# A change to a kernel

A Trainium2 kernel in raw Bass. Each change is traced through the code before it is run; then its result is given, and at the end why.

## The inputs

The reference program's inputs, by name, type and shape:

~~~text
x: float32 [8, 256, 256]
ctx_1024: float32 [8, 120, 256]
L0_attn_Wq: float32 [256, 1024]
L0_attn_Wk: float32 [256, 1024]
L0_attn_Wv: float32 [256, 1024]
L0_attn_Wo: float32 [1024, 256]
L0_attn_bo: float32 [256]
L0_xattn_Wq: float32 [256, 256]
L0_xattn_Wk: float32 [256, 256]
L0_xattn_Wv: float32 [256, 256]
L0_xattn_gru_wih: float32 [768, 256]
L0_xattn_gru_whh: float32 [768, 256]
L0_xattn_gru_bih: float32 [768]
L0_xattn_gru_bhh: float32 [768]
L0_xattn_slot_norm_w: float32 [256]
L0_xattn_input_norm_w: float32 [256]
L0_ffn_gate_w: float32 [256, 8]
L0_ffn_gate_b: float32 [8]
L0_ffn_sh_w1: float32 [256, 1024]
L0_ffn_sh_b1: float32 [1024]
L0_ffn_sh_w2: float32 [1024, 256]
L0_ffn_sh_b2: float32 [256]
L0_ffn_ew1: float32 [8, 256, 1024]
L0_ffn_eb1: float32 [8, 1024]
L0_ffn_ew2: float32 [8, 1024, 256]
L0_ffn_eb2: float32 [8, 256]
~~~

## The kernel

This version passes the check below. Parts that the changes do not touch are left out, as marked.

~~~python
import itertools
from contextlib import ExitStack
import concourse.bass as bass
from concourse import mybir
F32 = mybir.dt.float32
F16 = mybir.dt.float16
BF16 = mybir.dt.bfloat16
U32 = mybir.dt.uint32
I32 = mybir.dt.int32
ALU = mybir.AluOpType
ACT = mybir.ActivationFunctionType
AX = mybir.AxisListType.X
# ... lines 13 to 26 left out
def decoder_layer(nc, a, out):
    PE, SC, VE, PO, SY = nc.tensor, nc.scalar, nc.vector, nc.gpsimd, nc.sync
    NB, S, D = a["x"].shape
    M = a["ctx_1024"].shape[1]
    INNER = a["L0_attn_Wq"].shape[1]
    HD = 64
    E, _, I = a["L0_ffn_ew1"].shape
    T = NB * S
    NT, DC, IC = T // P, D // P, I // P
    PAIRS = INNER // P
    ITEMS = NB * PAIRS
# ... lines 38 to 48 left out
    with top:
# ... lines 50 to 122 left out
        ctxt = part(slots_flat, 0, NB * D).rearrange("p (b n) -> p b n", b=NB)
# ... lines 124 to 142 left out
        kq = [sb(held, f"kq{i}", [P, DC, NB * M], F16) for i in range(2)]
        b_tz = sb(held, "b_tz", [P, 6])
        snw = sb(held, "snw", [P, DC])
        ssc = sb(held, "ssc", [P, NB])
        rc = sb(held, "rc", [P, NB])
# ... lines 148 to 154 left out
        pnT = part(wst[3], 0, DC * NB * M).rearrange("p (c n) -> p c n", c=DC)
        vw = [w[:, :, :, :].rearrange("p c k n -> p (c k n)").rearrange("p (b n) -> p b n", b=NB) for w in wqkv]
# ... lines 157 to 159 left out
        half = NB * M // 2
        TURNS, CONTEXTS, FOLDS, KEYS = 6, 10, 14, 18
        SHARES_MADE = KEYS + 2 * (NG - 1)
        VW_SHARES = 2 * NB
        VW_EARLY = 5
        def prep_tensor(n):
# ... lines 166 to 177 left out
            elif n < CONTEXTS:
                ch, k = (n - TURNS) // 2, (n - TURNS) % 2
                if n == TURNS:
                    PE.wait_ge(c_scaled, NB)
                for at in range(NB // 2):
                    mm = PE.transpose(bank[:, at * M:at * M + M], ctxt[0:M, k * NB // 2 + at, ch * P:ch * P + P],
# ... lines 184 to 260 left out
        def context_mean():
            VE.wait_ge(c_sq, NB)
            VE.tensor_scalar(ssc[0:M, :], ssc[0:M, :], 1.0 / D, RMS_EPS, ALU.mult, ALU.add).then_inc(c_eps, 1)
        def context_root():
            PO.wait_ge(c_eps, 1)
            PO.tensor_tensor(rc[0:M, :], ssc[0:M, :], powh[0:M, 0:NB], ALU.pow).then_inc(c_rms, 1)
        def context_scale(b):
            VE.wait_ge(c_rms, 1)
            VE.tensor_scalar(ctxt[0:M, b, :], ctxt[0:M, b, :], rc[0:M, b:b + 1], None, ALU.mult).then_inc(c_scaled, 1)
        def vw_bank(i):
            return 6 if i == 0 else i - 1 if i < VW_EARLY else i % 4
        def vw_tensor(i):
            b, k = i // 2, i % 2
            before = [q for q in range(i) if vw_bank(q) == vw_bank(i)]
            if before:
                PE.wait_ge(vw_lo, before[-1] + 1)
            elif i == 0:
                PE.wait_ge(h_out, SHARES_MADE - KEYS)
            elif i == 1:
                PE.wait_ge(qk_out, 2 * ITEMS)
            elif i == 2:
                PE.wait_ge(v_out, ITEMS // 2)
            else:
                PE.wait_ge(masked, 4 * ITEMS)
            for r in range(DC):
                mm = PE.matmul(ps[0:M, vw_bank(i), 0:3 * P], pnT[:, r, b * M:(b + 1) * M],
                               wb[:, r, k * 3 * P:(k + 1) * 3 * P], start=r == 0, stop=r == DC - 1)
            mm.then_inc(vw_mm, 1)
        def vw_part(i, h):
            return vw[h][0:M, i // 2, i % 2 * 3 * P:(i % 2 + 1) * 3 * P]
        def vw_high(i):
            SC.wait_ge(vw_mm, i + 1)
            SC.mul(vw_part(i, 0), ps[0:M, vw_bank(i), 0:3 * P], WS).then_inc(vw_hi, 1)
        def vw_low(i):
            VE.wait_ge(vw_hi, i + 1)
            VE.scalar_tensor_tensor(vw_part(i, 1), ps[0:M, vw_bank(i), 0:3 * P], WS, vw_part(i, 0), ALU.mult,
                                    ALU.subtract).then_inc(vw_lo, 1)
        with ExitStack() as c:
            wo = [sb(c, f"wo{i}", [P, PAIRS, D], F16) for i in range(2)]
            bo = sb(c, "bo", [P, D])
            zrow = sb(c, "zrow", [P, D])
            qk = [sb(c, f"qk{i}", [P, 2, S]) for i in range(2)]
            v_sb = [sb(c, f"v{i}", [P, S // P, 2, P]) for i in range(2)]
            prob = [sb(c, f"prob{i}", [P, 2, 384]) for i in range(3)]
            pT = sb(c, "pT", [P, 2, 384])
            oT = [sb(c, f"oT{i}", [P, PAIRS, S], F16) for i in range(2)]
            nmx, den, rden = ([sb(c, f"{k}{u}", [P, 2, 2]) for u in range(2)] for k in ("nmx", "den", "rden"))
            bst = sb(c, "bst", [P, 2, 6])
            mv = sb(c, "mv", [P, 2, 2])
            ve = sb(c, "ve", [P, 2])
            rstd = sb(c, "rstd", [P, 2])
            warm = sb(c, "warm", [P, 1])
            bo_in = sem("bo_in")
            w_in = [sem(f"w_in{i}") for i in range(4)]
            x_in = [sem(f"x_in{i}") for i in range(3)]
            w_rest, w_hi, w_lo, bo_added = sem("w_rest"), sem("w_hi"), sem("w_lo"), sem("bo_added")
            x_turned, x_hi, x_lo = sem("x_turned"), sem("x_hi"), sem("x_lo")
            qk_mm, v_mm, s_mm, p_turned, o_mm, y_mm = (
                sem(k) for k in ("qk_mm", "v_mm", "s_mm", "p_turned", "o_mm", "y_mm"))
            qk_out, v_out, masked, exped = (sem(k) for k in ("qk_out", "v_out", "masked", "exped"))
            recip, normed, pT_out, o_hi, o_lo = (
                sem(k) for k in ("recip", "normed", "pT_out", "o_hi", "o_lo"))
            y_added, y_stat, y_rstd, y_out = (sem(k) for k in ("y_added", "y_stat", "y_rstd", "y_out"))
            nc.all_engine_barrier()
            FIRST, LAST = -2, ITEMS + 2
            X_EARLY = 2
            SHARES = PAIRS // 2
            WQ, WK, WV, WO = range(4)
            FIRST_COLS = INNER // 2
            CUTS = ((WQ, 0), (WK, 0), (WV, 0), (WQ, 1), (WK, 1), (WV, 1), (WO, 0), (WO, 1), (WO, 2), (WO, 3))
            HIGH_AT = {-2: (3,), -1: (4,), 0: (5,), 2: (6,), 3: (7,), 5: (8,), 7: (9,)}
            LOW_AT = {-1: (3,), 0: (4,), 1: (5,), 2: (6,), 3: (7,), 5: (8,), 7: (9,)}
            def weight_part(t, n, h):
                if n == WO:
                    return t[:, 2 * h:2 * h + 2, :]
                return t[:, :, h * FIRST_COLS:(h + 1) * FIRST_COLS]
            def query_tile(t):
                return slice(0, P) if t == 0 else slice(P, 3 * P)
            def output_share(j):
                m = j - 4
                return (m // PAIRS, m % PAIRS) if m >= 0 and m % 2 == 0 else None
            def batch_ending(j):
# ... lines 343 to 349 stand in the diff
                n = (j - 16) // 2
                return n if j % 2 == 0 and 0 <= n < SHARES_MADE else None
            def attention_sync():
                xv = a["x"].rearrange("b (t p) d -> p (b t) d", p=P)
                wv = {k: a[f"L0_attn_W{k}"].rearrange("(c p) n -> p c n", p=P) for k in "qkv"}
                into = [w[:, :].rearrange("p (c n) -> p c n", c=DC) for w in wst]
                SY.dma_start(xs[:, 0:2, :], xv[:, 0:2, :]).then_inc(x_in[0], 16)
                SY.dma_start(into[WQ][:, :, 0:FIRST_COLS], wv["q"][:, :, 0:FIRST_COLS]).then_inc(w_in[WQ], 16)
                SY.dma_start(into[WV][:, :, 0:FIRST_COLS], wv["v"][:, :, 0:FIRST_COLS]).then_inc(w_in[WV], 16)
                for n, k in ((WQ, "q"), (WK, "k"), (WV, "v")):
                    SY.dma_start(into[n][:, :, FIRST_COLS:INNER], wv[k][:, :, FIRST_COLS:INNER]).then_inc(w_rest, 16)
                SY.dma_start(wst[WO][:, :].rearrange("p (s n) -> p s n", s=PAIRS),
                             a["L0_attn_Wo"].rearrange("(s p) n -> p s n", p=P)).then_inc(w_in[WO], 16)
                bo_row = a["L0_attn_bo"].rearrange("(o d) -> o d", o=1)
                SY.dma_start(bo[:, :], bo_row.broadcast_to((P, D))).then_inc(bo_in, 16)
                SY.dma_start(xs[:, 4:NT, :], xv[:, 4:NT, :]).then_inc(x_in[2], 16)
                context_loads()
                SY.wait_ge(const_fill, 5)
                for rows in (rows_x, back_y):
                    SY.dma_start(rows[0:P, :], zrow[:, :]).then_inc(zeroed, 16)
            def attention_loads():
                xv = a["x"].rearrange("b (t p) d -> p (b t) d", p=P)
                wv = {k: a[f"L0_attn_W{k}"].rearrange("(c p) n -> p c n", p=P) for k in "qkv"}
                into = [w[:, :].rearrange("p (c n) -> p c n", c=DC) for w in wst]
                SC.dma_start(into[WK][:, :, 0:FIRST_COLS], wv["k"][:, :, 0:FIRST_COLS]).then_inc(w_in[WK], 16)
                SC.dma_start(xs[:, 2:4, :], xv[:, 2:4, :]).then_inc(x_in[1], 16)
                SC.wait_ge(const_fill, 4)
                SC.activation(warm[:, :], powh[:, 0:1], ACT.Exp)
            def attention_pool():
                def normalise(m):
                    PO.wait_ge(recip, m + 1)
                    for h in range(2):
                        for t in range(2):
                            r = query_tile(t)
                            PO.tensor_scalar(prob[m % 3][:, h, r], prob[m % 3][:, h, r], rden[m % 2][:, h, t:t + 1],
                                             1.0, ALU.mult, ALU.mult).then_inc(normed, 1)
                def add_bias(b):
                    PO.wait_ge(x_turned, b + 1)
                    PO.wait_ge(bo_in, 16)
                    rows = xs[:, 2 * b:2 * b + 2, :]
                    PO.tensor_tensor(rows, rows, bo[:, :].unsqueeze(1).broadcast_to((P, 2, D)),
                                     ALU.add).then_inc(bo_added, 1)
                def root(b):
                    PO.wait_ge(y_stat, 5 * (b + 1))
                    PO.tensor_tensor(rstd[:, :], ve[:, :], powh[:, 0:2], ALU.pow).then_inc(y_rstd, 1)
                for j in range(FIRST, LAST + 1):
                    if j % PAIRS == 1 and j // PAIRS < NB:
                        add_bias(j // PAIRS)
                    if 0 <= j < ITEMS:
                        normalise(j)
                    if batch_ending(j - 1) is not None:
                        root(batch_ending(j - 1))
                    if j == 17:
                        context_root()
                root(NB - 1)
                PO.wait_ge(zeroed, 32)
            def attention_tensor():
                def turn_inputs(b):
                    PE.wait_ge(x_in[min(b, 2)], 16)
                    bank = input_bank(b)
                    shares = (b - X_EARLY) * PAIRS // 2 - 5
                    if shares > 0:
                        PE.wait_ge(xw_out, shares)
                    for ch in range(DC):
                        for t in range(S // P):
                            tr = PE.transpose(ps[:, bank, ch * S + t * P:ch * S + t * P + P],
                                              xs[:, 2 * b + t, ch * P:ch * P + P], ident[:, :])
                    tr.then_inc(x_turned, 1)
                def turn_prob(m):
                    PE.wait_ge(normed, 4 * (m + 1))
                    if m >= 1:
                        PE.wait_ge(o_hi, m)
                        PE.wait_ge(o_lo, m)
                    for h in range(2):
                        for blk in range(3):
                            mm = PE.transpose(ps[:, 4 + h, blk * P:blk * P + P],
                                              prob[m % 3][:, h, blk * P:blk * P + P], ident[:, :])
                    mm.then_inc(p_turned, 1)
                def project_qk(n):
                    b, cols = n // PAIRS, slice(n % PAIRS * P, n % PAIRS * P + P)
                    if n >= 1:
                        PE.wait_ge(qk_out, 2 * n)
                    if n % PAIRS == 0:
                        PE.wait_ge(x_hi, b + 1)
                        PE.wait_ge(x_lo, b + 1)
                    for k in range(2):
                        if n == 0:
                            PE.wait_ge(w_lo, k + 1)
                        if n == PAIRS // 2:
                            PE.wait_ge(w_lo, k + 4)
                        w = [[wqkv[h][:, ch, k, cols] for h in range(2)] for ch in range(DC)]
                        x = [[batch_xT(h, b)[:, ch, :] for h in range(2)] for ch in range(DC)]
                        mm = split_matmuls(PE, ps[:, 0, k * S:(k + 1) * S], list(zip(w, x)))
                    mm.then_inc(qk_mm, 1)
                def scores(m):
                    PE.wait_ge(qk_out, 2 * (m + 1))
                    if m >= 1:
                        PE.wait_ge(masked, 4 * m)
                    for t in range(2):
                        for h in range(2):
                            r = slice(HD * h, HD * h + HD)
                            mm = PE.matmul(ps[:, 2 + h, query_tile(t)], qk[m % 2][r, 0, t * P:t * P + P],
                                           qk[m % 2][r, 1, 0:(t + 1) * P], start=True, stop=True)
                    mm.then_inc(s_mm, 1)
                def weigh_values(m):
                    PE.wait_ge(pT_out, 2 * (m + 1))
                    PE.wait_ge(v_out, m // 2 + 1)
                    for t, key, at in ((0, 0, 0), (1, 0, P), (1, 1, 2 * P)):
                        for h in range(2):
                            r = slice(HD * h, HD * h + HD)
                            mm = PE.matmul(ps[r, 4 + t, 384:512], v_sb[m // 2 % 2][:, key, m % 2, r],
                                           pT[:, h, at:at + P], start=key == 0, stop=key == t, skip_group_check=True)
                    mm.then_inc(o_mm, 1)
                def project_v(n):
                    b, cols = n // PAIRS, slice(n % PAIRS * P, n % PAIRS * P + 2 * P)
                    if n == 0:
                        PE.wait_ge(w_lo, 3)
                    else:
                        PE.wait_ge(v_out, n // 2)
                    if n == PAIRS // 2:
                        PE.wait_ge(w_lo, 6)
                    for t in range(S // P):
                        x = [[batch_xT(h, b)[:, ch, t * P:t * P + P] for h in range(2)] for ch in range(DC)]
                        w = [[wqkv[h][:, ch, 2, cols] for h in range(2)] for ch in range(DC)]
                        mm = split_matmuls(PE, ps[:, 1, t * 2 * P:(t + 1) * 2 * P], list(zip(x, w)))
                    mm.then_inc(v_mm, 1)
                def output_projection(b, slot):
                    PE.wait_ge(o_lo, b * PAIRS + slot + 2)
                    PE.wait_ge(o_hi, b * PAIRS + slot + 2)
                    if b == 0:
                        PE.wait_ge(w_lo, 7 + slot // 2)
                    if b == 0 and slot == 0:
                        PE.wait_ge(x_hi, 1)
                        PE.wait_ge(x_lo, 1)
                    elif b >= 1 and slot == 0:
                        PE.wait_ge(y_added, b)
                    for t in range(2):
                        o = [[oT[h][:, s, t * P:t * P + P] for h in range(2)] for s in (slot, slot + 1)]
                        w = [[wo[h][:, s, :] for h in range(2)] for s in (slot, slot + 1)]
                        mm = split_matmuls(PE, ps[:, 7, t * D:t * D + D], list(zip(o, w)), first=slot == 0 and t == 0,
                                           last=slot == PAIRS - 2, skip_group_check=True)
                    mm.then_inc(y_mm, 1)
                PE.wait_ge(const_cut, 1)
                for b in range(X_EARLY):
                    turn_inputs(b)
                for j in range(FIRST, LAST + 1):
                    if 0 <= j - 1 < ITEMS:
                        turn_prob(j - 1)
                    if 0 <= j + 1 < ITEMS:
# ... lines 499 to 508 stand in the diff
                        vw_tensor(0)
                    if output_share(j) is not None:
                        output_projection(*output_share(j))
                    if share_at(j) is not None:
                        turned = min(X_EARLY + (j + 2) // PAIRS, NB)
                        PE.wait_ge(x_hi, turned)
                        PE.wait_ge(x_lo, turned)
                        prep_tensor(share_at(j))
                    if batch_turned(j) is not None:
                        PE.wait_ge(x_hi, batch_turned(j))
                        PE.wait_ge(x_lo, batch_turned(j))
                        turn_inputs(batch_turned(j))
                for i in range(2, VW_EARLY):
                    vw_tensor(i)
            def attention_scalar():
                def inputs_high(b):
                    SC.wait_ge(x_turned, b + 1)
                    bank = input_bank(b)
                    SC.copy(batch_xT(0, b),
                            ps[:, bank, :].rearrange("p (c t) -> p c t", c=DC)).then_inc(x_hi, 1)
                def weight_high(i):
                    n, h = CUTS[i]
                    if n == WO or h == 0:
                        SC.wait_ge(w_in[n], 16)
                    else:
                        SC.wait_ge(w_rest, 48)
                    hi = wqkv[0][:, :, n, :] if n < 3 else wo[0][:, :, :]
                    src = wst[n][:, :].rearrange("p (c n) -> p c n", c=DC if n < 3 else PAIRS)
                    SC.mul(weight_part(hi, n, h), weight_part(src, n, h), WS).then_inc(w_hi, 1)
                def exponentials(m, h):
                    u = m % 2
                    SC.wait_ge(masked, 4 * m + 2 * (h + 1))
                    if h == 0 and m >= 2:
                        SC.wait_ge(recip, m - 1)
                    for t in range(2):
                        p = prob[m % 3][:, h, query_tile(t)]
                        SC.activation(p, p, ACT.Exp, bias=nmx[u][:, h, t:t + 1], scale=-1.0,
                                      accum_out=den[u][:, h, t:t + 1]).then_inc(exped, 1)
                def queries_and_keys(n):
                    SC.wait_ge(qk_mm, n + 1)
                    if n >= 2:
                        SC.wait_ge(s_mm, n - 1)
                    SC.mul(qk[n % 2][:, 0, :], ps[:, 0, 0:S], SCALE / WS).then_inc(qk_out, 1)
                    SC.mul(qk[n % 2][:, 1, :], ps[:, 0, S:2 * S], 1 / WS).then_inc(qk_out, 1)
                def probs_turned(m):
                    SC.wait_ge(p_turned, m + 1)
                    if m >= 1:
                        SC.wait_ge(o_mm, m)
                    SC.copy(pT[:, 1, :], ps[:, 5, 0:384]).then_inc(pT_out, 1)
                def heads_high(m):
                    slot, b = m % PAIRS, m // PAIRS
                    SC.wait_ge(o_mm, m + 1)
                    if b >= 1:
                        SC.wait_ge(y_mm, (b - 1) * SHARES + slot // 2 + 1)
                    SC.copy(oT[0][:, slot, :].rearrange("p (t q) -> p t q", t=2),
                            ps[:, 4:6, 384:512]).then_inc(o_hi, 1)
                inputs_high(0)
                weight_high(0)
                weight_high(1)
                inputs_high(1)
                weight_high(2)
# ... lines 570 to 580 stand in the diff
                        weight_high(i)
                    if 8 <= j < 8 + NB:
                        context_squares(j - 8)
                    share = share_at(j - 1)
                    if share is not None and share >= KEYS:
                        prep_scalar(share, 6)
                    if batch_turned(j) is not None:
                        inputs_high(batch_turned(j))
                    if j == ITEMS:
                        vw_high(0)
                        vw_high(1)
                for i in range(2, VW_EARLY):
                    vw_high(i)
            def attention_vector():
                def inputs_low(b):
                    VE.wait_ge(x_hi, b + 1)
                    bank = input_bank(b)
                    VE.tensor_tensor(batch_xT(1, b),
                                     ps[:, bank, :].rearrange("p (c t) -> p c t", c=DC),
                                     batch_xT(0, b), ALU.subtract).then_inc(x_lo, 1)
                def weight_low(i):
                    n, h = CUTS[i]
                    VE.wait_ge(w_hi, i + 1)
                    hi, lo = ((w[:, :, n, :] for w in wqkv) if n < 3 else (w[:, :, :] for w in wo))
                    src = wst[n][:, :].rearrange("p (c n) -> p c n", c=DC if n < 3 else PAIRS)
                    VE.scalar_tensor_tensor(weight_part(lo, n, h), weight_part(src, n, h), WS, weight_part(hi, n, h),
                                            ALU.mult, ALU.subtract).then_inc(w_lo, 1)
                def masks(m, h):
                    if h == 0:
                        VE.wait_ge(s_mm, m + 1)
                        if m >= 2:
                            VE.wait_ge(exped, 4 * (m - 1))
                        if m >= 3:
                            VE.wait_ge(p_turned, m - 2)
                    for t in range(2):
                        r = query_tile(t)
                        VE.tensor_tensor_reduce(prob[m % 3][:, h, r], ps[:, 2 + h, r], mask[:, r], -1.0, HIGHEST,
                                                ALU.add, ALU.min, nmx[m % 2][:, h, t:t + 1]).then_inc(masked, 1)
                def reciprocals(m):
                    VE.wait_ge(exped, 4 * (m + 1))
                    if m >= 2:
                        VE.wait_ge(normed, 4 * (m - 1))
                    VE.reciprocal(rden[m % 2][:, :, :], den[m % 2][:, :, :]).then_inc(recip, 1)
                def probs_turned(m):
                    VE.wait_ge(p_turned, m + 1)
                    if m >= 1:
                        VE.wait_ge(o_mm, m)
                    VE.tensor_copy(pT[:, 0, :], ps[:, 4, 0:384]).then_inc(pT_out, 1)
                def heads_low(m):
                    slot, b = m % PAIRS, m // PAIRS
                    hi, lo = (oT[i][:, slot, :].rearrange("p (t q) -> p t q", t=2) for i in range(2))
                    VE.wait_ge(o_hi, m + 1)
                    VE.tensor_tensor(lo, ps[:, 4:6, 384:512], hi, ALU.subtract).then_inc(o_lo, 1)
                def values_out(n):
                    VE.wait_ge(v_mm, n // 2 + 1)
                    if n >= 4:
                        VE.wait_ge(o_mm, n - 2)
                    VE.tensor_scalar(v_sb[n // 2 % 2][:, :, :, :],
                                     ps[:, 1, :].rearrange("p (t m n) -> p t m n", t=2, m=2), 1 / WS,
                                     None, ALU.mult).then_inc(v_out, 1)
                def add_projection(b):
                    rows = xs[:, 2 * b:2 * b + 2, :]
                    VE.wait_ge(bo_added, b + 1)
                    VE.wait_ge(y_mm, SHARES * (b + 1))
                    VE.scalar_tensor_tensor(rows, ps[:, 7, :].rearrange("p (t n) -> p t n", n=D), 1 / WS, rows, ALU.mult,
                                            ALU.add).then_inc(y_added, 1)
                    VE.wait_ge(y_added, b + 1)
                    for t in range(2):
                        VE.bn_stats(bst[:, t, :], xs[:, 2 * b + t, :]).then_inc(y_stat, 1)
                    VE.wait_ge(y_stat, 5 * b + 2)
                    if b >= 1:
                        VE.wait_ge(y_out, 2 * b)
                    for t in range(2):
                        VE.bn_aggr(mv[:, t, :], bst[:, t, :]).then_inc(y_stat, 1)
                    VE.wait_ge(y_stat, 5 * b + 4)
                    VE.tensor_scalar(ve[:, :].unsqueeze(2), mv[:, :, 1:2], LN_EPS, None,
                                     ALU.add).then_inc(y_stat, 1)
                def first_norm(b):
                    VE.wait_ge(y_rstd, b + 1)
                    for t in range(2):
                        row = xs[:, 2 * b + t, :]
                        VE.tensor_scalar(row, row, mv[:, t, 0:1], rstd[:, t:t + 1], ALU.subtract,
                                         ALU.mult).then_inc(y_out, 1)
                inputs_low(0)
                weight_low(0)
                weight_low(1)
                inputs_low(1)
                weight_low(2)
                VE.wait_ge(const_cut, 3)
                for j in range(FIRST, LAST + 1):
                    if 0 <= j - 1 < ITEMS:
                        probs_turned(j - 1)
                    if 0 <= j < ITEMS:
# ... lines 674 to 688 stand in the diff
                        first_norm(batch_ending(j - 2))
                    for i in LOW_AT.get(j, ()):
                        weight_low(i)
                    if j == 9:
                        constants_half()
                    if j == 10:
                        context_biases()
                    if j == 16:
                        context_mean()
                    if 18 <= j < 18 + NB:
                        context_scale(j - 18)
                    if batch_turned(j) is not None:
                        inputs_low(batch_turned(j))
                    if j in (ITEMS, ITEMS + 1):
                        vw_low(j - ITEMS)
                add_projection(NB - 1)
                vw_low(2)
                vw_low(3)
                first_norm(NB - 1)
            attention_sync()
            attention_loads()
            constants_pool()
            attention_scalar()
            constants_vector()
            attention_vector()
            attention_tensor()
            attention_pool()
            nc.all_engine_barrier()
        gate_in, gate_cut = sem("gate_in"), sem("gate_cut")
        tri_made, id_made, x_stored = sem("tri_made"), sem("id_made"), sem("x_stored")
        n_back, n_sum, n_stat, n_rstd, n_norm = (sem(k) for k in ("n_back", "n_sum", "n_stat", "n_rstd", "n_norm"))
        NSTAT = 2 * TG + 1
        n_forth, n_hi, n_lo, gate_mm, gate_out = (
            sem(k) for k in ("n_forth", "n_hi", "n_lo", "gate_mm", "gate_out"))
        s_out, r_line, hot_mm = sem("s_out"), sem("r_line"), sem("hot_mm")
        p_in = [sem(f"p_in{k}") for k in range(7)]
        b_in = sem("b_in")
        p_hi, p_lo = sem("p_hi"), sem("p_lo")
        tri, earlier, lg = (mask[:, k * P:(k + 1) * P] for k in range(3))
        lg = lg.rearrange("p (t e) -> p t e", e=E)
        SHARED_PIECES = 4
        NUMBERED = 58
        LATE = 4 * E - 8
        LAST_PIECE = SHARED_PIECES + 4 * E - 1
        def norm_pair(g):
            return 4 + 2 * (g % 2)
        def norm_back(g):
            PE.wait_ge(s_out, 2 * (STEPS - NG + g + 1))
            if g >= 2:
                PE.wait_ge(gate_out, g - 1)
            for t in range(TG):
                for ch in range(DC):
                    at = (t % 2) * D + ch * P
                    tr = PE.transpose(ps[:, norm_pair(g) + t // 2, at:at + P], slots[:, g, ch, t * P:t * P + P],
                                      ident[:, :])
            tr.then_inc(n_back, 1)
        def norm_sum(g):
            rows = xs[:, g * TG:(g + 1) * TG, :]
            VE.wait_ge(n_back, g + 1)
            VE.tensor_tensor(rows, ps[:, norm_pair(g):norm_pair(g) + 2, :].rearrange("p b (t d) -> p (b t) d", d=D),
                             rows, ALU.add).then_inc(n_sum, 1)
            VE.wait_ge(n_sum, g + 1)
            for t in range(TG):
                VE.bn_stats(st2[g % 2][:, t, :], xs[:, g * TG + t, :]).then_inc(n_stat, 1)
            VE.wait_ge(n_stat, NSTAT * g + TG)
            if g >= 2:
                VE.wait_ge(n_norm, TG * (g - 1))
            for t in range(TG):
                VE.bn_aggr(mv2[g % 2][:, t, :], st2[g % 2][:, t, :]).then_inc(n_stat, 1)
            VE.wait_ge(n_stat, NSTAT * g + 2 * TG)
            VE.tensor_scalar(ve2[g % 2][:, :].unsqueeze(2), mv2[g % 2][:, :, 1:2], LN_EPS, None,
                             ALU.add).then_inc(n_stat, 1)
        def norm_root(g):
            PO.wait_ge(n_stat, NSTAT * (g + 1))
            if g >= 2:
                PO.wait_ge(n_norm, TG * (g - 1))
            PO.tensor_tensor(rs2[g % 2][:, :], ve2[g % 2][:, :], powh[:, 0:TG], ALU.pow).then_inc(n_rstd, 1)
        def norm_scale(g):
            VE.wait_ge(n_rstd, g + 1)
            for t in range(TG):
# ... lines 769 to 1367 left out
        with ExitStack() as c:
# ... lines 1369 to 1848 left out
            def experts_scalar():
                def turned(i):
# ... lines 1851 to 1871 left out
                turned(0)
                turned(1)
                front(0)
                turned(2)
                front(1)
                for i in range(NTILE):
                    if i + 3 < NTILE:
                        turned(i + 3)
# ... lines 1880 to 1884 left out
            def experts_vector():
                def turned(i):
# ... lines 1887 to 1919 left out
                turned(0)
                turned(1)
                shared_out(NG - 1)
                for i in range(2):
                    biased(i, expert[i])
                    hidden_low(i)
                    if i == 0:
                        turned(2)
                        shared_base(NG - 1)
                for i in range(NTILE):
                    if i + 3 < NTILE:
                        turned(i + 3)
# ... lines 1932 to 2023 left out
~~~

## The check

Each version is built for the chip and then run in the instruction-level simulator with its race detector on. The run must end, and the outputs must be finite and agree with the reference within bounds. A version can fail by a data race, a semaphore race, a deadlock, NaN or inf, wrong values, a read of memory that it has not written, or a refusal by the build. The simulator fills memory that was never written with NaN and refuses most reads of bytes that still belong to an earlier tile.

## Change 1, to the kernel above

~~~diff
--- before.py
+++ after.py
@@ -343,7 +343,7 @@
                 share = output_share(j)
                 return share[0] if share is not None and share[1] == PAIRS - 2 else None
             def batch_turned(j):
-                return j // PAIRS + X_EARLY if j % PAIRS == 5 and j // PAIRS + X_EARLY < NB else None
+                return j // PAIRS + X_EARLY if j % PAIRS == 4 and j // PAIRS + X_EARLY < NB else None
             def input_bank(b):
                 return 7 if b == 0 else 6
             def share_at(j):
@@ -499,10 +499,10 @@
                         scores(j + 1)
                     if j == ITEMS:
                         vw_tensor(1)
+                    if j + 2 < ITEMS:
+                        project_qk(j + 2)
                     if 0 <= j - 1 < ITEMS:
                         weigh_values(j - 1)
-                    if j + 2 < ITEMS:
-                        project_qk(j + 2)
                     if j + 1 < ITEMS and j % 2 == 1:
                         project_v(j + 1)
                     if j == ITEMS - 1:
@@ -570,11 +570,12 @@
                 for j in range(FIRST, LAST + 1):
                     if 0 <= j - 1 < ITEMS:
                         probs_turned(j - 1)
-                        heads_high(j - 1)
                     if 0 <= j + 1 < ITEMS:
                         exponentials(j + 1, 0)
                     if j + 2 < ITEMS:
                         queries_and_keys(j + 2)
+                    if 0 <= j - 1 < ITEMS:
+                        heads_high(j - 1)
                     if 0 <= j + 1 < ITEMS:
                         exponentials(j + 1, 1)
                     for i in HIGH_AT.get(j, ()):
@@ -674,15 +675,14 @@
                         reciprocals(j)
                     if 0 <= j + 1 < ITEMS:
                         masks(j + 1, 0)
-                    if 0 <= j - 1 < ITEMS:
-                        heads_low(j - 1)
-                    if 0 <= j + 1 < ITEMS:
                         masks(j + 1, 1)
                     if 0 <= j < ITEMS and j % 2 == 0:
                         values_out(j)
                     share = share_at(j - 1)
                     if share is not None and share < KEYS:
                         prep_vector(share)
+                    if 0 <= j - 1 < ITEMS:
+                        heads_low(j - 1)
                     if batch_ending(j - 1) is not None:
                         add_projection(batch_ending(j - 1))
                     if batch_ending(j - 2) is not None:
~~~

### Trace

1. Hunks in order:
- `batch_turned(j)`: residue 5 becomes 4. This moves `turn_inputs`, `inputs_high` and `inputs_low` for b >= 2 one item earlier (bank 6 through `input_bank`, `batch_xT`, x_turned, x_hi, x_lo, xw_out).
- PE loop: `project_qk(j + 2)` (bank 0, qk_mm) goes before `weigh_values(j - 1)` (banks 4 and 5, o_mm).
- SC loop: `heads_high(j - 1)` (banks 4 and 5, oT[0], o_hi) goes after `queries_and_keys(j + 2)`.
- VE loop: `heads_low(j - 1)` (banks 4 and 5, oT[1], o_lo) goes after both masks, `values_out` and `prep_vector`.

2. Sizes. `CUTS` has four WO parts of two slots each, so PAIRS = 8. One bank holds DC*S = 512 columns. Shares below KEYS = 18 reach j = 16+34 = 50 in a loop that ends at ITEMS+2, so NB is at least 6. Batch 4 therefore exists in any case.

3. Trips of `batch_turned`. Before: j = 5, 13, 21 for b = 2, 3, 4. After: j = 4, 12, 20. In `turn_inputs`, `shares = (b - X_EARLY) * PAIRS // 2 - 5` gives -5, -1, 3 for b = 2, 3, 4. So b = 2 and 3 have no xw_out wait, and no share has been issued by j = 12. Bank 6 is covered there by `PE.wait_ge(x_hi, batch_turned(j))` and the x_lo twin: at j = 4 both ask for 2, made by `inputs_high(1)` and `inputs_low(1)` before the loops. These two trips close.

4. Trip j = 20, b = 4, on PE. `share_at(20)` is (20-16)/2 = 2, so `prep_tensor(2)` is issued just before the turn. Then x_hi and x_lo are asked for 4, which the j = 12 trip made. Then `turn_inputs(4)` runs `PE.wait_ge(xw_out, 3)`. Question: who makes the third xw_out? Shares 0 and 1 came from j = 16 and 18, share 2 from j = 20.

5. Evacuation of share 2. VE runs `share = share_at(j - 1)` and `prep_vector(share)` for share < KEYS, so share 2 is evacuated at j = 21. SC's branch takes only `share >= KEYS`. At j = 20 VE has `share_at(19)`, which is None. When VE arrives at the end of trip 20, only shares 0 and 1 have been handled.

6. End of trip 20 on the other engines. SC runs `inputs_high(4)`, waiting `x_turned >= 5`. That increment comes from PE's `turn_inputs(4)`, held at xw_out >= 3. VE runs `inputs_low(4)`, waiting `x_hi >= 5`, which comes from SC's held `inputs_high(4)`. VE's `prep_vector(2)` lies behind that wait in program order. The cycle is PE -> VE trip 21 -> SC -> PE. PO increments none of x_turned or x_hi in its printed body.

7. Does xw_out rise once per share? The bodies of `prep_tensor` and `prep_vector` are left out. The formula fits one per share exactly: for j = 8q+5, shares issued are 4q-5, and the wait asks for 4q-5 (q = 2 gives 3). In the old order `prep_vector(2)` at VE trip 21 preceded `inputs_low(4)` of the same trip, so the wait was just satisfiable. Had two shares been enough to reach 3, the wait would no longer guard share 2, whose bank would be open to overwriting. The exact fit makes one increment the strong reading.

8. Hunk 2, could PE and SC cross? At trip j, `project_qk(j + 2)` waits `qk_out >= 2(j+2)`, made by `queries_and_keys(j + 1)` in SC trip j-1. At j = 10 that is 24 from item 11. `weigh_values(9)` waits pT_out 20, made by SC and VE `probs_turned(9)` at the head of trip 10. No back edge appears.

9. Hunk 3 at j = 10: `queries_and_keys(12)` waits qk_mm 13, and PE issues `project_qk(12)` before the weighing. Its `s_mm >= 11` comes from `scores(10)` in trip 9. `heads_high(9)` then waits o_mm 10, also reachable. The next `turn_prob(10)` asks o_hi and o_lo for 10, so banks 4 and 5 stay unwritten by transposes until both reads are done.

10. Hunk 4 at j = 10: `masks(11, 0)` waits s_mm 12 from PE trip 10, exped 40 and p_turned 9, all earlier work. `values_out(10)` waits v_mm 6 from trip 9 and o_mm 8 from `weigh_values(7)`. `heads_low(9)` still waits o_hi 10, so SC and VE reads of banks 4 and 5 do not overlap. `output_projection` at trip j asks o_lo for j-2, completed by trip j-2. At the first trip, j = -2, the guards skip the heads. The reorderings hold.

11. Weighing. The three reorderings close. The earlier turn makes PE ask at trip 20 for an evacuation that VE performs at trip 21, behind a wait on that turn. This does not depend on timing. The residual doubt is the unseen xw_out increment. Forecast: deadlock at j = 20.

Verdict before the run: it deadlocks (chance of passing: 4 in 100).

### Result

The version deadlocked.

~~~text
DeadlockException: Deadlock detected!
simulate(): machine quiescent with 27 timeline(s) still parked — deadlock:
  core 0 I-1677: parked on SemWait { wait: SyncWait { sync_type: semaphore, id: 130, ant_name: Some("x_hi"), wait_mode: sem_ge_imm, wait_value: Some(5), wait_reg: None }, receive_overhead_ns: 7 }
  core 0 I-3651: parked on SemWait { wait: SyncWait { sync_type: semaphore, id: 108, ant_name: Some("xw_out"), wait_mode: sem_ge_imm, wait_value: Some(3), wait_reg: None }, receive_overhead_ns: 29 }
  core 0 I-503: parked on SemWait { wait: SyncWait { sync_type: semaphore, id: 129, ant_name: Some("x_turned"), wait_mode: sem_ge_imm, wait_value: Some(5), wait_reg: None }, receive_overhead_ns: 8 }
  core 0 I-6097: parked on SemWait { wait: SyncWait { sync_type: semaphore, id: 142, ant_name: Some("recip"), wait_mode: sem_ge_imm, wait_value: Some(22), wait_reg: None }, receive_overhead_ns: 35 }
[cut]
~~~

## Trying a fix

Steps 4 to 6 found it: residue 4 in `batch_turned`. In the uncut parked lines, xw_out 3 is PE's `turn_inputs(4)`, x_turned 5 is SC's `inputs_high(4)`, and x_hi 5 is VE's `inputs_low(4)`, ahead of trip 21's `prep_vector(2)`. Residue 5 lets that evacuation come first.

~~~diff
--- before.py
+++ after.py
@@ -344,5 +344,5 @@
                 return share[0] if share is not None and share[1] == PAIRS - 2 else None
             def batch_turned(j):
-                return j // PAIRS + X_EARLY if j % PAIRS == 4 and j // PAIRS + X_EARLY < NB else None
+                return j // PAIRS + X_EARLY if j % PAIRS == 5 and j // PAIRS + X_EARLY < NB else None
             def input_bank(b):
                 return 7 if b == 0 else 6
~~~

At j = 21 VE reaches `prep_vector(2)` before `inputs_low(4)`, so PE's wait for xw_out 3 is met; later batches repeat this with four more shares. The `turned` arithmetic fits residue 5 too: share 3 at j = 22 asks for x_hi 5. The three reorderings stay, and their printed waits close. The remaining risk is a left-out wait in `prep_tensor` or `prep_vector` that relied on the old place of the heads, which seems small. Chance of passing: 94 in 100.

The patched version passed the check.

The pass confirms that residue 5 removes the deadlock and that the three reorderings pass together; none was run alone, and the patched version was not run on a chip. The patch cures the fault by undoing the one line at fault. It gives up the turn one trip earlier for batches from 2 on, so the hunk on `batch_turned` is lost whole. That `prep_vector` makes the third increment still rests on left-out lines.

## Why change 1 failed

The rule comes from the code: in-order streams hang when each, in a circle, waits for an increment queued behind the unmet wait of the next. Before the change, `turn_inputs(4)` was met because `prep_vector(2)` preceded `inputs_low(4)` within VE's trip 21. A chip would hang too, since the Trainium skill's page on debugging hangs lists unsatisfiable semaphore waits as a cause.

The trace in hindsight. Steps 4 to 6 decided it, and they hold. Step 7 rested on the left-out bodies of `prep_tensor` and `prep_vector` and took one xw_out per share as a strong reading; the park at trip 20 and the pass with the turn back at j = 21 fit that. Steps 8 to 10 cleared the reorderings, and the patched version keeps them. Step 3 let the turns at j = 4 and 12 close on the waits for bank 6 alone; whether `inputs_high(2)` may write `batch_xT` while `project_qk(7)` of batch 0 is still to come rests on the left-out body of `batch_xT`.

To carry over. When a step moves to an earlier trip of interleaved engine loops, recompute the count it waits for against the trip in which the other engine makes that increment, including any wait that precedes it in that engine's order. Recompute the later waits that guard the same bank as well.
